# A change to a kernel

A Trainium2 kernel in Tile for eight cores. Each change is traced through the code before it is run; then its result is given, and at the end why.

## The inputs

From the reference program:

~~~python
kernel_name = 'mk_flamingo_gated_d1_seqx_r8_df9345'
~~~

The reference program's inputs, by name, type and shape, before any split over the cores:

~~~text
x: bfloat16 [8, 256, 128]
ctx_1024: bfloat16 [8, 256, 128]
g_xattn: bfloat16 [1]
g_ffn: bfloat16 [1]
L0_xattn_Wq: bfloat16 [128, 128]
L0_xattn_bq: bfloat16 [128]
L0_xattn_Wk: bfloat16 [128, 128]
L0_xattn_bk: bfloat16 [128]
L0_xattn_Wv: bfloat16 [128, 128]
L0_xattn_bv: bfloat16 [128]
L0_xattn_Er: bfloat16 [256, 8]
L0_ffn_gate_w: bfloat16 [15, 128]
L0_ffn_fc1_w: bfloat16 [15, 256, 128]
L0_ffn_fc1_b: bfloat16 [15, 256]
L0_ffn_geglu_mult: bfloat16 [15, 128]
L0_ffn_fc2_w: bfloat16 [15, 128, 128]
L0_ffn_fc2_b: bfloat16 [15, 128]
L0_ffn_s_fc1_w: bfloat16 [512, 128]
L0_ffn_s_fc1_b: bfloat16 [512]
L0_ffn_s_geglu_mult: bfloat16 [256]
L0_ffn_s_fc2_w: bfloat16 [128, 256]
L0_ffn_s_fc2_b: bfloat16 [128]
~~~

## The kernel

This version passes the check below.

~~~python
import concourse.bass as bass
from concourse import mybir
BF = mybir.dt.bfloat16
F32 = mybir.dt.float32
U32 = mybir.dt.uint32
ACT = mybir.ActivationFunctionType
ALU = mybir.AluOpType
AX = mybir.AxisListType
C0 = 4
IPW = 140
BIG = -1.0e30
SCALE = 8.0 ** -0.5
ALL8 = ("core_a", "core_b", "hbm")
def input_shard_spec():
    return {
        "x": (ALL8, None, None),
        "ctx_1024": (ALL8, None, None),
        "L0_ffn_s_fc1_w": (ALL8, None),
        "L0_ffn_s_fc1_b": (ALL8,),
        "L0_ffn_fc2_w": (None, ALL8, None),
        "L0_ffn_s_fc2_w": (ALL8, None),
    }
def kernel(tc, ins, outs):
    nc = tc.nc
    ET = mybir.EngineType
    with (
        tc.sbuf_pool(name="sb", bufs=1) as sb,
        tc.sbuf_pool(name="wk", bufs=3) as wk,
        tc.psum_pool(name="ps", bufs=2) as ps,
        tc.manual_schedule(engines={ET.PE, ET.Activation, ET.DVE, ET.Pool, ET.SP}),
    ):
        _body(nc, tc, ins, outs[0], sb, wk, ps)
def _body(nc, tc, ins, out, sb, wk, ps):
    def T(shape, name, dt=BF):
        return sb.tile(shape, dt, name=name)
    def mtile(shape, dt, name):
        return ps.tile(shape, dt, name=name, tag="m")
    x_sb = T([128, 2, 128], "x_sb")
    ctx_sb = T([128, 2, 128], "ctx_sb")
    ipad = T([128, IPW], "ipad")
    wqkv = T([128, 3, 128], "wqkv")
    wq2 = T([128, 128], "wq2")
    bk = T([128, 1], "bk")
    er = T([128, 2, 8], "er")
    m4 = T([128, 4], "m4")
    m16 = T([128, 16], "m16")
    mask1t = T([128, 16, 32], "mask1")
    ErS = T([128, 3, 384], "ErS")
    gx = T([128, 2], "gx")
    bv_bc = T([128, 128], "bv_bc")
    w1n = T([128, 4, 128], "w1n")
    wsn = T([64, 128], "wsn")
    w2n = T([120, 2, 128], "w2n")
    w2sn = T([16, 2, 128], "w2sn")
    slA = T([128, 64], "slA")
    slB = T([128, 784], "slB")
    GA = T([128, 8, 64], "GA")
    GB = T([128, 8, 784], "GB")
    mu = T([17, 128], "mu")
    gwn = T([16, 128], "gwn")
    fb = T([128, 128], "fb")
    wz = T([128, 256], "wz")
    eps = T([128, 1], "eps", F32)
    xh = T([128, 2, 128], "xh")
    erz = T([128, 2, 544], "erz")
    xT = T([128, 264], "xT")
    V1 = T([128, 2, 16, 9], "V1")
    xh2 = T([128, 2, 128], "xh2")
    comb = T([128, 2, 128], "comb")
    W1 = [T([128, 16, 32], f"W1_{i}") for i in range(8)]
    W2 = [T([128, 16, 11, 4], f"W2_{i}") for i in range(2)]
    PTa = T([128, 16, 256], "PTa")
    PTb = T([128, 16, 128], "PTb")
    qT = T([128, 256], "qT")
    kT = T([128, 256], "kT")
    cT = T([128, 256], "cT")
    wT = T([128, 3, 128], "wT")
    wqR = T([128, 16, 4, 8], "wqR")
    x1 = T([128, 2, 128], "x1", F32)
    xb = T([128, 2, 128], "xb", F32)
    nc.scalar.preload_act_table_set("natural_log_exp_and_others")
    nc.sync.dma_start(x_sb[:], ins["x"][0].rearrange("(p b) d -> p b d", b=2))
    nc.scalar.dma_start(er[:], ins["L0_xattn_Er"][:, :].rearrange("(b p) d -> p b d", p=128))
    nc.sync.dma_start(wqkv[:, 0, :], ins["L0_xattn_Wq"][:, :])
    with nc.allow_non_contiguous_dma(reason="bias columns"):
        nc.scalar.dma_start(wq2[:, 127:128], ins["L0_xattn_bq"][:].rearrange("(p o) -> p o", o=1))
    nc.sync.dma_start(ctx_sb[:], ins["ctx_1024"][0].rearrange("(p b) d -> p b d", b=2))
    nc.scalar.dma_start(wqkv[:, 1, :], ins["L0_xattn_Wk"][:, :])
    nc.sync.dma_start(wqkv[:, 2, :], ins["L0_xattn_Wv"][:, :])
    with nc.allow_non_contiguous_dma(reason="bias columns"):
        nc.sync.dma_start(bk[:], ins["L0_xattn_bk"][:].rearrange("(p o) -> p o", o=1))
    nc.sync.dma_start(wsn[:], ins["L0_ffn_s_fc1_w"][:, :])
    nc.sync.dma_start(w2n[:], ins["L0_ffn_fc2_w"][:, :, :].rearrange("e d f -> (e d) f").rearrange("(k p) f -> p k f", p=120))
    blk = (nc.sync.partition_id() * 15) // 4
    nc.sync.dma_start(w1n[:], ins["L0_ffn_fc1_w"][:, :, :].rearrange("e f d -> (e f) d")[bass.ds(blk * 128, 512), :]
                      .rearrange("(j p) d -> p j d", p=128))
    nc.sync.dma_start(slB[127:128, 0:512],
                      ins["L0_ffn_fc1_b"][:, :].rearrange("(o e) f -> o (e f)", o=1)[:, bass.ds(blk * 128, 512)])
    nc.sync.dma_start(w2sn[:], ins["L0_ffn_s_fc2_w"][:, :].rearrange("d (u f) -> d u f", u=2))
    nc.sync.dma_start(slA[127:128, :], ins["L0_ffn_s_fc1_b"][:].rearrange("(o f) -> o f", o=1))
    nc.sync.dma_start(mu[0:2, :], ins["L0_ffn_s_geglu_mult"][:].rearrange("(t p) -> t p", p=128))
    nc.sync.dma_start(mu[2:17, :], ins["L0_ffn_geglu_mult"][:, :])
    nc.sync.dma_start(gwn[0:15, :], ins["L0_ffn_gate_w"][:, :])
    nc.sync.dma_start(gx[:, 0:1], ins["g_xattn"][:].partition_broadcast(128))
    nc.sync.dma_start(gx[:, 1:2], ins["g_ffn"][:].partition_broadcast(128))
    nc.sync.dma_start(bv_bc[:], ins["L0_xattn_bv"][:].partition_broadcast(128))
    def zero(eng, ap):
        eng.memset(ap.bitcast(U32), 0)
    ident = ipad[:, C0:C0 + 128]
    mask1 = mask1t[:]
    zero(nc.vector, wz[:])
    zero(nc.vector, erz[:].rearrange("p a b -> p (a b)"))
    nc.vector.memset(eps[:], 1e-5)
    nc.vector.memset(xh[:, :, 127:128], 1.0)
    zero(nc.vector, xT[:, 256:264])
    zero(nc.gpsimd, ipad[:])
    nc.gpsimd.affine_select(out=ipad[:], in_=ipad[:], pattern=[[-1, IPW]], compare_op=ALU.not_equal, fill=1.0,
                            base=C0, channel_multiplier=1)
    with nc.allow_low_precision("sums of zeros and one 1"):
        nc.vector.tensor_reduce(m4[:], ident.rearrange("p (s i d) -> p i s d", s=4, i=4), AX.XY, ALU.add)
        nc.vector.tensor_reduce(m16[:], ident.rearrange("p (h d) -> p h d", d=8), AX.X, ALU.add)
    nc.vector.tensor_copy(mask1, m16[:].unsqueeze(2).to_broadcast([128, 16, 32]))
    zero(nc.gpsimd, ErS[:].rearrange("p a b -> p (a b)"))
    nc.gpsimd.affine_select(out=ErS[96:128, :, 256:384], in_=ErS[96:128, :, 256:384], pattern=[[0, 3], [-1, 128]],
                            compare_op=ALU.is_ge, fill=BIG, base=-1, channel_multiplier=1)
    for f in range(2):
        nc.gpsimd.tensor_copy(W2[f][96:128], ident[96:128, 96:100].unsqueeze(1).unsqueeze(1).to_broadcast([32, 16, 11, 4]))
    nc.gpsimd.memset(V1[:, :, :, 8:9], 1.0)
    bk32 = T([128, 1], "bk32", F32)
    nc.gpsimd.tensor_copy(bk32[:], bk[:])
    nc.gpsimd.memset(xh2[:, :, 127:128], 1.0)
    zero(nc.gpsimd, comb[:].rearrange("p a b -> p (a b)"))
    nc.gpsimd.memset(comb[:, :, 15:16], 1.0)
    zero(nc.gpsimd, fb[:])
    nc.gpsimd.dma_start(fb[0:15, :], ins["L0_ffn_fc2_b"][:, :])
    nc.gpsimd.dma_start(fb[15:16, :], ins["L0_ffn_s_fc2_b"][:].rearrange("(o d) -> o d", o=1))
    gws = T([16, 128], "gws")
    nc.gpsimd.tensor_tensor(gws[0:15, :], gwn[0:15, :], gwn[0:15, 127:128].to_broadcast([15, 128]), ALU.subtract)
    S0 = ps.tile([128, 2, 512], F32, name="S0", tag="S")
    def spin(n):
        for _ in range(n):
            nc.tensor.matmul(S0[:, 1, 0:256], wz[:, 0:128], wz[:], start=True, stop=True)
    spin(12)
    def stats(src):
        mv = wk.tile([128, 2, 2], F32, name="mv")
        st = wk.tile([128, 2, 6], F32, name="st")
        for b in range(2):
            nc.vector.bn_stats(st[:, b, :], src[:, b, :])
        for b in range(2):
            nc.vector.bn_aggr(mv[:, b, :], st[:, b, :])
        rs = wk.tile([128, 2], F32, name="rs")
        nc.scalar.activation(rs[:], mv[:, :, 1], ACT.Ln, bias=eps[:])
        nc.scalar.activation(rs[:], rs[:], ACT.Exp, scale=-0.5)
        return mv, rs
    def normed(src, dst, mv, rs):
        for b in range(2):
            nc.vector.tensor_scalar(dst[:, b, 0:127], src[:, b, 0:127], mv[:, b, 0:1], rs[:, b:b + 1],
                                    ALU.subtract, ALU.mult)
    mv1, rs1 = stats(x_sb)
    for b in range(2):
        nc.vector.tensor_copy(
            erz[:, b, :].rearrange("p (i c) -> p i c", c=136)[:, :, 0:128].rearrange(
                "p i (s e) -> p i s e", e=32)[:, :, 0:3, 0:8],
            er[:, b, :].unsqueeze(1).unsqueeze(1).to_broadcast([128, 4, 3, 8]))
    def e_mm(b):
        for i in range(4):
            nc.tensor.matmul(S0[:, 0, 128 * b:128 * b + 132], erz[:, b, 128 * i:128 * i + 128],
                             ipad[:, C0 - i:C0 - i + 132], start=(b == 0 and i == 0), stop=(b == 1 and i == 3),
                             skip_group_check=True)
    e_mm(0)
    nc.vector.tensor_scalar(wq2[:, 0:127], wqkv[:, 0, 0:127], wqkv[:, 0, 127:128], None, ALU.subtract)
    tq = mtile([128, 128], BF, "tq")
    nc.tensor.transpose(tq[:], wq2[:], ident)
    e_mm(1)
    normed(x_sb, xh, mv1, rs1)
    nc.scalar.copy(wT[:, 0, :], tq[:])
    nc.scalar.copy(wqR[:], tq[:].rearrange("p (h d) -> p h d", d=8).unsqueeze(2).to_broadcast([128, 16, 4, 8]))
    t1 = mtile([128, 2, 128], BF, "t1")
    for b in range(2):
        nc.tensor.transpose(t1[:, b, :], xh[:, b, :], ident)
    nc.vector.tensor_copy(xT[:, 0:256].rearrange("d (p b) -> d b p", b=2), t1[:])
    tkc = ps.tile([128, 2, 1024], BF, name="tkc", tag="S")
    for i in range(2):
        nc.tensor.transpose(tkc[:, 0, 128 * i:128 * i + 128], ctx_sb[:, i, :], ident)
    nc.vector.tensor_copy(cT[:].rearrange("d (p b) -> d b p", b=2), tkc[:, 0, 0:256].rearrange("d (b p) -> d b p", b=2))
    nc.tensor.transpose(tkc[:, 1, 0:128], wqkv[:, 1, :], ident)
    nc.scalar.copy(wT[:, 1, :], tkc[:, 1, 0:128])
    spin(1)
    for s in range(3):
        nc.scalar.copy(ErS[32 * s:32 * s + 32, s, 0:260], S0[32 * s:32 * s + 32, 0, 0:260])
    q_ps = mtile([128, 256], F32, "q_ps")
    nc.tensor.matmul(q_ps[:], wT[:, 0, :], xT[:, 0:256], start=True, stop=True)
    nc.vector.tensor_copy(qT[:], q_ps[:])
    def rp_mm(f, hb):
        xv = xT[:, 132 * f:132 * f + 132].rearrange("p (k s i) -> p k s i", s=3, i=4)
        rp = ps.tile([128, 8, 11, 4], F32, name="rp", tag="r")
        for h in range(8):
            for s in range(3):
                nc.tensor.matmul(rp[32 * s:32 * s + 32, h, :, :],
                                 wqR[:, 8 * hb + h, :, :].rearrange("p a b -> p (a b)"),
                                 xv[:, :, s, :], start=True, stop=True)
        return rp
    def build_w2(f, hb, rp):
        nc.vector.tensor_tensor(
            W2[f][0:96, 8 * hb:8 * hb + 8, :, :], rp[0:96],
            m4[0:96].unsqueeze(1).unsqueeze(1).to_broadcast([96, 8, 11, 4]), ALU.mult)
    def build_w1(ic):
        nc.vector.tensor_tensor(
            W1[ic][:], qT[:, 32 * ic:32 * ic + 32].unsqueeze(1).to_broadcast([128, 16, 32]), mask1, ALU.mult)
    build_w1(0)
    rp = rp_mm(0, 0)
    build_w2(0, 0, rp)
    k_ps = mtile([128, 256], F32, "k_ps")
    nc.tensor.matmul(k_ps[:], wT[:, 1, :], cT[:], start=True, stop=True)
    nc.scalar.activation(kT[:], k_ps[:], ACT.Identity, bias=bk32[:])
    build_w1(1)
    rp = rp_mm(0, 1)
    build_w2(0, 1, rp)
    rp10 = rp_mm(1, 0)
    tv = mtile([128, 128], BF, "tv")
    nc.tensor.transpose(tv[:], wqkv[:, 2, :], ident)
    nc.scalar.copy(wT[:, 2, :], tv[:])
    v_ps = mtile([128, 2, 128], F32, "v_ps")
    for b in range(2):
        nc.tensor.matmul(v_ps[:, b, :], cT[:, 128 * b:128 * b + 128], wT[:, 2, :], start=True, stop=True)
    nc.scalar.copy(V1[:, :, :, 0:8], v_ps[:].rearrange("p b (h d) -> p b h d", d=8))
    def score_bank(S, ic, jb):
        nc.tensor.matmul(S, kT[:, 128 * jb:128 * jb + 128], W1[ic][:], start=True, stop=False,
                         skip_group_check=True)
        for gi in range(8):
            g = 8 * ic + gi
            s, slot = g % 3, g // 3
            c0 = 255 - 4 * g + 128 * jb
            nc.tensor.matmul(S[:, :, 4 * gi:4 * gi + 4], ErS[:, s, c0:c0 + 128],
                             W2[slot // 11][:, :, slot % 11, :], start=False,
                             stop=(gi == 7), skip_group_check=True)
    def scores(icp, jb):
        S = ps.tile([128, 2, 16, 32], F32, name="S", tag="S")
        for u in range(2):
            score_bank(S[:, u, :, :], 2 * icp + u, jb)
        pt, i0 = (PTa, 64 * icp) if jb == 0 else (PTb, 64 * icp - 128)
        nc.scalar.activation(
            pt[:, :, i0:i0 + 64].rearrange("p h (u i) -> p u h i", u=2), S[:], ACT.Exp, scale=SCALE)
    scores(0, 0)
    build_w1(2)
    build_w1(3)
    rp11 = rp_mm(1, 1)
    scores(1, 0)
    build_w2(1, 0, rp10)
    build_w2(1, 1, rp11)
    build_w1(4)
    build_w1(5)
    build_w1(6)
    build_w1(7)
    w1s = T([128, 4, 128], "w1s")
    wss = T([64, 128], "wss")
    nc.vector.tensor_tensor(w1s[:], w1n[:], w1n[:, :, 127:128].to_broadcast([128, 4, 128]), ALU.subtract)
    nc.vector.tensor_tensor(wss[:], wsn[:], wsn[:, 127:128].to_broadcast([64, 128]), ALU.subtract)
    scores(2, 0)
    muT = T([128, 17], "muT")
    gT = T([128, 16], "gT")
    tm = mtile([128, 64], BF, "tm")
    tw = mtile([128, 864], BF, "tw")
    nc.tensor.transpose(tm[:, 0:17], mu[:], ident[0:17, 0:17])
    nc.tensor.transpose(tm[:, 32:47], gws[0:15, :], ident[0:15, 0:15])
    for j in range(4):
        nc.tensor.transpose(tw[:, 128 * j:128 * j + 128], w1s[:, j, :], ident)
    nc.tensor.transpose(tw[:, 784:848], wss[:], ident[0:64, 0:64])
    for u in range(2):
        nc.tensor.transpose(tw[:, 512 + 16 * u:528 + 16 * u], w2sn[:, u, :], ident[0:16, 0:16])
        nc.tensor.transpose(tw[:, 544 + 120 * u:664 + 120 * u], w2n[:, u, :], ident[0:120, 0:120])
    nc.vector.tensor_copy(muT[:], tm[:, 0:17])
    nc.vector.tensor_copy(gT[:, 0:15], tm[:, 32:47])
    nc.vector.tensor_copy(slA[0:127, :], tw[0:127, 784:848])
    nc.vector.tensor_copy(slB[0:127, 0:512], tw[0:127, 0:512])
    nc.vector.tensor_tensor(slB[:, 512:784].rearrange("p (u d) -> p u d", d=16),
                            tw[:, 512:784].rearrange("p (u d) -> p u d", d=16),
                            muT[:].unsqueeze(2).to_broadcast([128, 17, 16]), ALU.mult)
    with tc.collective(replica_groups=[list(range(8))], shared_outs=[GA[:], GB[:]], sems=1) as cc:
        (recv,) = cc.sems
        inc = cc.remote_dma_broadcast_einops(GA[:], slA[:], remote_sem=recv, repeat="R p f -> S p R f")
        inc += cc.remote_dma_broadcast_einops(GB[:], slB[:], remote_sem=recv, repeat="R p f -> S p R f")
        cc.wait_inc(recv, inc, acquire=[GA[:], GB[:]])
    scores(3, 0)
    tg = T([128, 2], "tg", F32)
    ta = T([128, 2], "ta", F32)
    tb = T([128, 2], "tb", F32)
    tsg = T([128, 2], "tsg", F32)
    nc.scalar.activation(ta[:], gx[:], ACT.Abs)
    nc.scalar.activation(tsg[:], gx[:], ACT.Sign)
    nc.scalar.activation(ta[:], ta[:], ACT.Exp, scale=-2.0)
    nc.vector.tensor_scalar(tb[:], ta[:], 1.0, None, ALU.add)
    nc.vector.reciprocal(tb[:], tb[:])
    nc.vector.tensor_scalar(ta[:], ta[:], -1.0, 1.0, ALU.mult, ALU.add)
    nc.vector.tensor_tensor(ta[:], ta[:], tb[:], ALU.mult)
    nc.vector.tensor_tensor(tg[:], ta[:], tsg[:], ALU.mult)
    nc.vector.scalar_tensor_tensor(
        xb[:], bv_bc[:].unsqueeze(1).to_broadcast([128, 2, 128]), tg[:, 0:1], x_sb[:], ALU.mult, ALU.add)
    scores(2, 1)
    scores(3, 1)
    def w1T(u, t):
        if u < 2:
            return GA[:].rearrange("p r f -> p (r f)")[:, 256 * t + 128 * u:256 * t + 128 * u + 128]
        k = 2 * (u - 2) + t
        r = max(r for r in range(8) if r * 15 // 4 <= k)
        j = k - r * 15 // 4
        return GB[:, r, 128 * j:128 * j + 128]
    def w2T(u):
        return GB[:, :, 512 + 16 * u:528 + 16 * u]
    def spin2(n):
        wp = ps.tile([128, 512], F32, name="wp", tag="r")
        for _ in range(n):
            nc.tensor.matmul(wp[:, 0:256], wz[:, 0:128], wz[:], start=True, stop=True)
    def weighted_values():
        O = mtile([128, 2, 16, 9], F32, "O")
        for b in range(2):
            for h in range(16):
                nc.tensor.matmul(O[:, b, h, :], PTa[:, h, :].rearrange("j (p b) -> j b p", b=2)[:, b, :],
                                 V1[:, 0, h, :], start=(b == 0 and h == 0), stop=False, skip_group_check=True)
        for b in range(2):
            for h in range(16):
                nc.tensor.matmul(O[64:128, b, h, :], PTb[:, h, :].rearrange("j (p b) -> j b p", b=2)[:, b, :],
                                 V1[:, 1, h, :], start=False, stop=True, skip_group_check=True)
        rec = wk.tile([128, 2, 16], F32, name="rec")
        nc.vector.reciprocal(rec[:], O[:, :, :, 8])
        at = wk.tile([128, 2, 16, 8], F32, name="at")
        nc.vector.scalar_tensor_tensor(
            at[:], O[:, :, :, 0:8], tg[:, 0:1],
            rec[:].unsqueeze(3).to_broadcast([128, 2, 16, 8]), ALU.mult, ALU.mult)
        nc.vector.tensor_tensor(x1[:], at[:].rearrange("p b h d -> p b (h d)"), xb[:], ALU.add)
    x2T = T([128, 256], "x2T")
    combT = T([128, 256], "combT")
    mine = T([128, 2, 128], "mine")
    def moe():
        spin2(20)
        mv, rs = stats(x1)
        normed(x1, xh2, mv, rs)
        t3 = mtile([128, 256], BF, "t3")
        for b in range(2):
            nc.tensor.transpose(t3[:, 128 * b:128 * b + 128], xh2[:, b, :], ident)
        nc.vector.tensor_copy(x2T[:], t3[:])
        groups = [(0, 1)] + [(2 + 2 * i, 3 + 2 * i) for i in range(7)] + [(16,)]
        XG, GE, XC, A, BB = {}, {}, {}, {}, {}
        def pe_xg(k):
            S = ps.tile([128, 2, 2, 256], F32, name="XG", tag="S")
            for t in (1, 0):
                for i, u in enumerate(groups[k]):
                    nc.tensor.matmul(S[:, 1 - t, i, :], w1T(u, t), x2T[:], start=True, stop=True)
            XG[k] = S
        def act_gelu(k):
            n = len(groups[k])
            GE[k] = wk.tile([128, 2, 256], BF, name="ge")
            nc.scalar.activation(GE[k][:, 0:n, :], XG[k][:, 0, 0:n, :], ACT.Gelu)
        def pe_b(k):
            B = ps.tile([128, 4, 256], BF, name="B", tag="r")
            e0 = groups[k][0] - 2
            for e in range(e0, min(15, e0 + 4)):
                for b in range(2):
                    nc.tensor.transpose(B[:, e - e0, 128 * b:128 * b + 128],
                                        comb[:, b, e:e + 1].to_broadcast([128, 128]), ident)
            BB[k], BB[k + 1] = B[:, 0:2, :], B[:, 2:4, :]
        def dve_t(k):
            n = len(groups[k])
            XC[k] = wk.tile([128, 2, 256], BF, name="xc")
            nc.vector.tensor_tensor(XC[k][:, 0:n, :], XG[k][:, 1, 0:n, :], GE[k][:, 0:n, :], ALU.mult)
            if k == 0:
                A[k] = XC[k]
        def dve_a(k):
            n = len(groups[k])
            A[k] = wk.tile([128, 2, 256], BF, name="a")
            nc.vector.tensor_tensor(A[k][:, 0:n, :], XC[k][:, 0:n, :], BB[k][:, 0:n, :], ALU.mult)
        def pe_y(k):
            for i, u in enumerate(groups[k]):
                for b in range(2):
                    nc.tensor.matmul(y[:, b, :], A[k][:, i, 128 * b:128 * b + 128], w2T(u),
                                     start=(k == 0 and i == 0 and b == 0), stop=(k == 8), skip_group_check=True)
        spin2(2)
        lg = mtile([128, 2, 16], F32, "lg")
        for b in range(2):
            nc.tensor.matmul(lg[:, b, 0:15], x2T[:, 128 * b:128 * b + 128], gT[:, 0:15], start=True, stop=True)
        mx = wk.tile([128, 2, 8], F32, name="mx")
        nmx = wk.tile([128, 2], F32, name="nmx")
        ex = wk.tile([128, 2, 15], F32, name="ex")
        em = wk.tile([128, 2, 15], F32, name="em")
        sa = wk.tile([128, 2], F32, name="sa")
        st3 = wk.tile([128, 2], F32, name="st3")
        for b in range(2):
            nc.vector.max(mx[:, b, :], lg[:, b, 0:15])
        nc.vector.tensor_scalar(nmx[:], mx[:, :, 0], -1.0, None, ALU.mult)
        for b in range(2):
            nc.scalar.activation(ex[:, b, :], lg[:, b, 0:15], ACT.Exp, bias=nmx[:, b:b + 1],
                                 accum_out=sa[:, b:b + 1])
        nc.scalar.preload_act_table_set("gelu_and_others")
        pe_xg(0)
        pe_xg(1)
        for b in range(2):
            nc.vector.scalar_tensor_tensor(em[:, b, :], lg[:, b, 0:15], mx[:, b, 2:3], ex[:, b, :],
                                           ALU.is_ge, ALU.mult, accum_out=st3[:, b:b + 1])
        nc.vector.scalar_tensor_tensor(st3[:], sa[:], 1e-20, st3[:], ALU.mult, ALU.add)
        nc.vector.reciprocal(st3[:], st3[:])
        nc.vector.tensor_tensor(comb[:, :, 0:15], em[:], st3[:].unsqueeze(2).to_broadcast([128, 2, 15]), ALU.mult)
        y = mtile([128, 2, 128], F32, "y")
        spin2(6)
        pe_b(1)
        tcm = mtile([128, 256], BF, "tcm")
        for b in range(2):
            nc.tensor.transpose(tcm[:, 128 * b:128 * b + 128], comb[:, b, :], ident)
        pe_b(3)
        for k in range(9):
            act_gelu(k)
            dve_t(k)
            if k >= 2:
                dve_a(k - 1)
            if k == 2:
                nc.vector.tensor_copy(combT[:], tcm[:])
            if k < 7:
                pe_xg(k + 2)
            if k in (3, 5):
                pe_b(k + 2)
            if k == 1:
                pe_y(0)
            if k >= 3:
                pe_y(k - 2)
        dve_a(8)
        pe_y(7)
        for b in range(2):
            nc.tensor.matmul(y[:, b, :], combT[:, 128 * b:128 * b + 128], fb[:], start=False, stop=False,
                             skip_group_check=True)
        pe_y(8)
        nc.vector.scalar_tensor_tensor(mine[:], y[:], tg[:, 1:2], x1[:], ALU.mult, ALU.add)
    weighted_values()
    moe()
    every = T([128, 8, 256], "every")
    with tc.collective(replica_groups=[list(range(8))], shared_outs=[every[:]], sems=1) as cc:
        (recv,) = cc.sems
        inc = cc.remote_dma_broadcast_einops(every[:], mine[:].rearrange("p b d -> p (b d)"), remote_sem=recv,
                                             repeat="R p f -> S p R f")
        cc.wait_inc(recv, inc, acquire=[every[:]])
    nc.sync.dma_start(out[:, :, :].rearrange("r (p b) d -> p r (b d)", b=2), every[:])
~~~

## The check

Each version is built for the chip and then run in the instruction-level simulator with its race detector on. The run must end, and the outputs must be finite and agree with the reference within bounds. A version can fail by a data race, a semaphore race, a deadlock, NaN or inf, wrong values, a read of memory that it has not written, or a refusal by the build. The simulator fills memory that was never written with NaN and refuses most reads of bytes that still belong to an earlier tile. Tile gives a tile its slot at its first write; tiles of one tag take their slots in the order in which the code first writes them, while other ready work may be reordered; a deadlock over slots is found when the kernel is built.

## Change 1, to the kernel above

~~~diff
--- before.py
+++ after.py
@@ -58,7 +58,7 @@
     GB = T([128, 8, 784], "GB")
     mu = T([17, 128], "mu")
     gwn = T([16, 128], "gwn")
-    fb = T([128, 128], "fb")
+    fb = T([128, 4, 128], "fb")
     wz = T([128, 256], "wz")
     eps = T([128, 1], "eps", F32)
     xh = T([128, 2, 128], "xh")
@@ -66,11 +66,11 @@
     xT = T([128, 264], "xT")
     V1 = T([128, 2, 16, 9], "V1")
     xh2 = T([128, 2, 128], "xh2")
-    comb = T([128, 2, 128], "comb")
+    comb = T([128, 2, 16, 32], "comb")
     W1 = [T([128, 16, 32], f"W1_{i}") for i in range(8)]
     W2 = [T([128, 16, 11, 4], f"W2_{i}") for i in range(2)]
     PTa = T([128, 16, 256], "PTa")
-    PTb = T([128, 16, 128], "PTb")
+    PTb = T([128, 16, 256], "PTb")
     qT = T([128, 256], "qT")
     kT = T([128, 256], "kT")
     cT = T([128, 256], "cT")
@@ -126,20 +126,26 @@
     for f in range(2):
         nc.gpsimd.tensor_copy(W2[f][96:128], ident[96:128, 96:100].unsqueeze(1).unsqueeze(1).to_broadcast([32, 16, 11, 4]))
     nc.gpsimd.memset(V1[:, :, :, 8:9], 1.0)
+    zero(nc.gpsimd, PTb[:, :, 0:128])
     bk32 = T([128, 1], "bk32", F32)
     nc.gpsimd.tensor_copy(bk32[:], bk[:])
     nc.gpsimd.memset(xh2[:, :, 127:128], 1.0)
-    zero(nc.gpsimd, comb[:].rearrange("p a b -> p (a b)"))
-    nc.gpsimd.memset(comb[:, :, 15:16], 1.0)
-    zero(nc.gpsimd, fb[:])
-    nc.gpsimd.dma_start(fb[0:15, :], ins["L0_ffn_fc2_b"][:, :])
-    nc.gpsimd.dma_start(fb[15:16, :], ins["L0_ffn_s_fc2_b"][:].rearrange("(o d) -> o d", o=1))
+    zero(nc.gpsimd, comb[:].rearrange("p a b c -> p (a b c)"))
+    nc.gpsimd.memset(comb[:, :, 15, 0:1], 1.0)
+    zero(nc.gpsimd, fb[:].rearrange("p a b -> p (a b)"))
+    for j in range(4):
+        n = min(4, 15 - 4 * j)
+        nc.gpsimd.dma_start(fb[0:32 * n:32, j, :], ins["L0_ffn_fc2_b"][4 * j:4 * j + n, :])
+    nc.gpsimd.dma_start(fb[96:97, 3, :], ins["L0_ffn_s_fc2_b"][:].rearrange("(o d) -> o d", o=1))
     gws = T([16, 128], "gws")
     nc.gpsimd.tensor_tensor(gws[0:15, :], gwn[0:15, :], gwn[0:15, 127:128].to_broadcast([15, 128]), ALU.subtract)
-    S0 = ps.tile([128, 2, 512], F32, name="S0", tag="S")
+    def stile(shape, name, dt=F32):
+        return ps.tile(shape, dt, name=name, tag="S", bufs=4)
+    S0 = stile([128, 512], "S0")
+    wp0 = stile([128, 256], "wp0")
     def spin(n):
         for _ in range(n):
-            nc.tensor.matmul(S0[:, 1, 0:256], wz[:, 0:128], wz[:], start=True, stop=True)
+            nc.tensor.matmul(wp0[:], wz[:, 0:128], wz[:], start=True, stop=True)
     spin(12)
     def stats(src):
         mv = wk.tile([128, 2, 2], F32, name="mv")
@@ -152,10 +158,10 @@
         nc.scalar.activation(rs[:], mv[:, :, 1], ACT.Ln, bias=eps[:])
         nc.scalar.activation(rs[:], rs[:], ACT.Exp, scale=-0.5)
         return mv, rs
-    def normed(src, dst, mv, rs):
-        for b in range(2):
-            nc.vector.tensor_scalar(dst[:, b, 0:127], src[:, b, 0:127], mv[:, b, 0:1], rs[:, b:b + 1],
-                                    ALU.subtract, ALU.mult)
+    def normed(src, dst, mv, rs, eng1=nc.vector):
+        for b in range(2):
+            (eng1 if b else nc.vector).tensor_scalar(
+                dst[:, b, 0:127], src[:, b, 0:127], mv[:, b, 0:1], rs[:, b:b + 1], ALU.subtract, ALU.mult)
     mv1, rs1 = stats(x_sb)
     for b in range(2):
         nc.vector.tensor_copy(
@@ -164,7 +170,7 @@
             er[:, b, :].unsqueeze(1).unsqueeze(1).to_broadcast([128, 4, 3, 8]))
     def e_mm(b):
         for i in range(4):
-            nc.tensor.matmul(S0[:, 0, 128 * b:128 * b + 132], erz[:, b, 128 * i:128 * i + 128],
+            nc.tensor.matmul(S0[:, 128 * b:128 * b + 132], erz[:, b, 128 * i:128 * i + 128],
                              ipad[:, C0 - i:C0 - i + 132], start=(b == 0 and i == 0), stop=(b == 1 and i == 3),
                              skip_group_check=True)
     e_mm(0)
@@ -179,15 +185,16 @@
     for b in range(2):
         nc.tensor.transpose(t1[:, b, :], xh[:, b, :], ident)
     nc.vector.tensor_copy(xT[:, 0:256].rearrange("d (p b) -> d b p", b=2), t1[:])
-    tkc = ps.tile([128, 2, 1024], BF, name="tkc", tag="S")
+    tc_ = stile([128, 2, 128], "tc_", BF)
     for i in range(2):
-        nc.tensor.transpose(tkc[:, 0, 128 * i:128 * i + 128], ctx_sb[:, i, :], ident)
-    nc.vector.tensor_copy(cT[:].rearrange("d (p b) -> d b p", b=2), tkc[:, 0, 0:256].rearrange("d (b p) -> d b p", b=2))
-    nc.tensor.transpose(tkc[:, 1, 0:128], wqkv[:, 1, :], ident)
-    nc.scalar.copy(wT[:, 1, :], tkc[:, 1, 0:128])
+        nc.tensor.transpose(tc_[:, i, :], ctx_sb[:, i, :], ident)
+    tk = stile([128, 128], "tk", BF)
+    nc.tensor.transpose(tk[:], wqkv[:, 1, :], ident)
+    nc.vector.tensor_copy(cT[:].rearrange("d (p b) -> d b p", b=2), tc_[:])
+    nc.scalar.copy(wT[:, 1, :], tk[:])
     spin(1)
     for s in range(3):
-        nc.scalar.copy(ErS[32 * s:32 * s + 32, s, 0:260], S0[32 * s:32 * s + 32, 0, 0:260])
+        nc.scalar.copy(ErS[32 * s:32 * s + 32, s, 0:260], S0[32 * s:32 * s + 32, 0:260])
     q_ps = mtile([128, 256], F32, "q_ps")
     nc.tensor.matmul(q_ps[:], wT[:, 0, :], xT[:, 0:256], start=True, stop=True)
     nc.vector.tensor_copy(qT[:], q_ps[:])
@@ -204,8 +211,8 @@
         nc.vector.tensor_tensor(
             W2[f][0:96, 8 * hb:8 * hb + 8, :, :], rp[0:96],
             m4[0:96].unsqueeze(1).unsqueeze(1).to_broadcast([96, 8, 11, 4]), ALU.mult)
-    def build_w1(ic):
-        nc.vector.tensor_tensor(
+    def build_w1(ic, eng=nc.vector):
+        eng.tensor_tensor(
             W1[ic][:], qT[:, 32 * ic:32 * ic + 32].unsqueeze(1).to_broadcast([128, 16, 32]), mask1, ALU.mult)
     build_w1(0)
     rp = rp_mm(0, 0)
@@ -216,17 +223,15 @@
     build_w1(1)
     rp = rp_mm(0, 1)
     build_w2(0, 1, rp)
-    rp10 = rp_mm(1, 0)
     tv = mtile([128, 128], BF, "tv")
     nc.tensor.transpose(tv[:], wqkv[:, 2, :], ident)
     nc.scalar.copy(wT[:, 2, :], tv[:])
-    v_ps = mtile([128, 2, 128], F32, "v_ps")
-    for b in range(2):
-        nc.tensor.matmul(v_ps[:, b, :], cT[:, 128 * b:128 * b + 128], wT[:, 2, :], start=True, stop=True)
-    nc.scalar.copy(V1[:, :, :, 0:8], v_ps[:].rearrange("p b (h d) -> p b h d", d=8))
-    def score_bank(S, ic, jb):
-        nc.tensor.matmul(S, kT[:, 128 * jb:128 * jb + 128], W1[ic][:], start=True, stop=False,
+    def qk(ic, jb):
+        S = stile([128, 16, 32], "S")
+        nc.tensor.matmul(S[:], kT[:, 128 * jb:128 * jb + 128], W1[ic][:], start=True, stop=False,
                          skip_group_check=True)
+        return S
+    def rel_exp(S, ic, jb):
         for gi in range(8):
             g = 8 * ic + gi
             s, slot = g % 3, g // 3
@@ -234,29 +239,36 @@
             nc.tensor.matmul(S[:, :, 4 * gi:4 * gi + 4], ErS[:, s, c0:c0 + 128],
                              W2[slot // 11][:, :, slot % 11, :], start=False,
                              stop=(gi == 7), skip_group_check=True)
-    def scores(icp, jb):
-        S = ps.tile([128, 2, 16, 32], F32, name="S", tag="S")
-        for u in range(2):
-            score_bank(S[:, u, :, :], 2 * icp + u, jb)
-        pt, i0 = (PTa, 64 * icp) if jb == 0 else (PTb, 64 * icp - 128)
-        nc.scalar.activation(
-            pt[:, :, i0:i0 + 64].rearrange("p h (u i) -> p u h i", u=2), S[:], ACT.Exp, scale=SCALE)
-    scores(0, 0)
+        pt = PTa if jb == 0 else PTb
+        nc.scalar.activation(pt[:, :, 32 * ic:32 * ic + 32], S[:], ACT.Exp, scale=SCALE)
+    def scores(ic, jb):
+        rel_exp(qk(ic, jb), ic, jb)
+    S00 = qk(0, 0)
+    v_ps = mtile([128, 2, 128], F32, "v_ps")
+    for b in range(2):
+        nc.tensor.matmul(v_ps[:, b, :], cT[:, 128 * b:128 * b + 128], wT[:, 2, :], start=True, stop=True)
+    nc.scalar.copy(V1[:, :, :, 0:8], v_ps[:].rearrange("p b (h d) -> p b h d", d=8))
+    rp10 = rp_mm(1, 0)
+    S10 = qk(1, 0)
+    rel_exp(S00, 0, 0)
+    rel_exp(S10, 1, 0)
     build_w1(2)
     build_w1(3)
     rp11 = rp_mm(1, 1)
-    scores(1, 0)
+    scores(2, 0)
+    scores(3, 0)
     build_w2(1, 0, rp10)
     build_w2(1, 1, rp11)
     build_w1(4)
-    build_w1(5)
-    build_w1(6)
-    build_w1(7)
+    build_w1(5, nc.gpsimd)
+    build_w1(6, nc.gpsimd)
+    build_w1(7, nc.gpsimd)
     w1s = T([128, 4, 128], "w1s")
     wss = T([64, 128], "wss")
     nc.vector.tensor_tensor(w1s[:], w1n[:], w1n[:, :, 127:128].to_broadcast([128, 4, 128]), ALU.subtract)
     nc.vector.tensor_tensor(wss[:], wsn[:], wsn[:, 127:128].to_broadcast([64, 128]), ALU.subtract)
-    scores(2, 0)
+    scores(4, 0)
+    scores(5, 0)
     muT = T([128, 17], "muT")
     gT = T([128, 16], "gT")
     tm = mtile([128, 64], BF, "tm")
@@ -281,7 +293,8 @@
         inc = cc.remote_dma_broadcast_einops(GA[:], slA[:], remote_sem=recv, repeat="R p f -> S p R f")
         inc += cc.remote_dma_broadcast_einops(GB[:], slB[:], remote_sem=recv, repeat="R p f -> S p R f")
         cc.wait_inc(recv, inc, acquire=[GA[:], GB[:]])
-    scores(3, 0)
+    scores(6, 0)
+    scores(7, 0)
     tg = T([128, 2], "tg", F32)
     ta = T([128, 2], "ta", F32)
     tb = T([128, 2], "tb", F32)
@@ -296,8 +309,10 @@
     nc.vector.tensor_tensor(tg[:], ta[:], tsg[:], ALU.mult)
     nc.vector.scalar_tensor_tensor(
         xb[:], bv_bc[:].unsqueeze(1).to_broadcast([128, 2, 128]), tg[:, 0:1], x_sb[:], ALU.mult, ALU.add)
-    scores(2, 1)
-    scores(3, 1)
+    scores(4, 1)
+    scores(5, 1)
+    scores(6, 1)
+    scores(7, 1)
     def w1T(u, t):
         if u < 2:
             return GA[:].rearrange("p r f -> p (r f)")[:, 256 * t + 128 * u:256 * t + 128 * u + 128]
@@ -319,7 +334,7 @@
                                  V1[:, 0, h, :], start=(b == 0 and h == 0), stop=False, skip_group_check=True)
         for b in range(2):
             for h in range(16):
-                nc.tensor.matmul(O[64:128, b, h, :], PTb[:, h, :].rearrange("j (p b) -> j b p", b=2)[:, b, :],
+                nc.tensor.matmul(O[:, b, h, :], PTb[:, h, :].rearrange("j (p b) -> j b p", b=2)[:, b, :],
                                  V1[:, 1, h, :], start=False, stop=True, skip_group_check=True)
         rec = wk.tile([128, 2, 16], F32, name="rec")
         nc.vector.reciprocal(rec[:], O[:, :, :, 8])
@@ -329,46 +344,40 @@
             rec[:].unsqueeze(3).to_broadcast([128, 2, 16, 8]), ALU.mult, ALU.mult)
         nc.vector.tensor_tensor(x1[:], at[:].rearrange("p b h d -> p b (h d)"), xb[:], ALU.add)
     x2T = T([128, 256], "x2T")
-    combT = T([128, 256], "combT")
+    combT = T([128, 4, 256], "combT")
     mine = T([128, 2, 128], "mine")
+    Bsb = T([128, 16, 256], "Bsb")
     def moe():
         spin2(20)
         mv, rs = stats(x1)
-        normed(x1, xh2, mv, rs)
+        normed(x1, xh2, mv, rs, nc.gpsimd)
         t3 = mtile([128, 256], BF, "t3")
         for b in range(2):
             nc.tensor.transpose(t3[:, 128 * b:128 * b + 128], xh2[:, b, :], ident)
         nc.vector.tensor_copy(x2T[:], t3[:])
         groups = [(0, 1)] + [(2 + 2 * i, 3 + 2 * i) for i in range(7)] + [(16,)]
-        XG, GE, XC, A, BB = {}, {}, {}, {}, {}
+        X, G, GE, XC, A = {}, {}, {}, {}, {}
         def pe_xg(k):
-            S = ps.tile([128, 2, 2, 256], F32, name="XG", tag="S")
-            for t in (1, 0):
+            G[k] = stile([128, 2, 256], "G")
+            X[k] = stile([128, 2, 256], "X")
+            for t, dst in ((1, G[k]), (0, X[k])):
                 for i, u in enumerate(groups[k]):
-                    nc.tensor.matmul(S[:, 1 - t, i, :], w1T(u, t), x2T[:], start=True, stop=True)
-            XG[k] = S
+                    nc.tensor.matmul(dst[:, i, :], w1T(u, t), x2T[:], start=True, stop=True)
         def act_gelu(k):
             n = len(groups[k])
             GE[k] = wk.tile([128, 2, 256], BF, name="ge")
-            nc.scalar.activation(GE[k][:, 0:n, :], XG[k][:, 0, 0:n, :], ACT.Gelu)
-        def pe_b(k):
-            B = ps.tile([128, 4, 256], BF, name="B", tag="r")
-            e0 = groups[k][0] - 2
-            for e in range(e0, min(15, e0 + 4)):
-                for b in range(2):
-                    nc.tensor.transpose(B[:, e - e0, 128 * b:128 * b + 128],
-                                        comb[:, b, e:e + 1].to_broadcast([128, 128]), ident)
-            BB[k], BB[k + 1] = B[:, 0:2, :], B[:, 2:4, :]
+            nc.scalar.activation(GE[k][:, 0:n, :], G[k][:, 0:n, :], ACT.Gelu)
         def dve_t(k):
             n = len(groups[k])
-            XC[k] = wk.tile([128, 2, 256], BF, name="xc")
-            nc.vector.tensor_tensor(XC[k][:, 0:n, :], XG[k][:, 1, 0:n, :], GE[k][:, 0:n, :], ALU.mult)
+            XC[k] = wk.tile([128, 2, 256], BF, name="xc", bufs=9)
+            nc.vector.tensor_tensor(XC[k][:, 0:n, :], X[k][:, 0:n, :], GE[k][:, 0:n, :], ALU.mult)
             if k == 0:
                 A[k] = XC[k]
-        def dve_a(k):
+        def mul_a(k, eng=nc.vector):
             n = len(groups[k])
-            A[k] = wk.tile([128, 2, 256], BF, name="a")
-            nc.vector.tensor_tensor(A[k][:, 0:n, :], XC[k][:, 0:n, :], BB[k][:, 0:n, :], ALU.mult)
+            e = groups[k][0] - 2
+            A[k] = wk.tile([128, 2, 256], BF, name="a", bufs=8)
+            eng.tensor_tensor(A[k][:, 0:n, :], XC[k][:, 0:n, :], Bsb[:, e:e + n, :], ALU.mult)
         def pe_y(k):
             for i, u in enumerate(groups[k]):
                 for b in range(2):
@@ -398,35 +407,34 @@
                                            ALU.is_ge, ALU.mult, accum_out=st3[:, b:b + 1])
         nc.vector.scalar_tensor_tensor(st3[:], sa[:], 1e-20, st3[:], ALU.mult, ALU.add)
         nc.vector.reciprocal(st3[:], st3[:])
-        nc.vector.tensor_tensor(comb[:, :, 0:15], em[:], st3[:].unsqueeze(2).to_broadcast([128, 2, 15]), ALU.mult)
+        nc.vector.tensor_tensor(comb[:, :, 0:15, 0], em[:], st3[:].unsqueeze(2).to_broadcast([128, 2, 15]), ALU.mult)
         y = mtile([128, 2, 128], F32, "y")
-        spin2(6)
-        pe_b(1)
-        tcm = mtile([128, 256], BF, "tcm")
-        for b in range(2):
-            nc.tensor.transpose(tcm[:, 128 * b:128 * b + 128], comb[:, b, :], ident)
-        pe_b(3)
+        for jj in range(2):
+            tcm = ps.tile([128, 2, 256], BF, name="tcm", tag="r")
+            for j in range(2):
+                for b in range(2):
+                    nc.tensor.transpose(
+                        tcm[:, j, 128 * b:128 * b + 128],
+                        comb[:, b, :, :].rearrange("p e c -> p (e c)")[:, 256 * jj + 128 * j:256 * jj + 128 * j + 128], ident)
+            nc.vector.tensor_copy(combT[:, 2 * jj:2 * jj + 2, :], tcm[:])
+        for j in range(4):
+            for q in range(4):
+                if 4 * j + q < 15:
+                    nc.gpsimd.partition_broadcast(Bsb[:, 4 * j + q, :], combT[32 * q:32 * q + 1, j, :])
         for k in range(9):
             act_gelu(k)
             dve_t(k)
-            if k >= 2:
-                dve_a(k - 1)
-            if k == 2:
-                nc.vector.tensor_copy(combT[:], tcm[:])
             if k < 7:
                 pe_xg(k + 2)
-            if k in (3, 5):
-                pe_b(k + 2)
-            if k == 1:
+            if k == 0:
                 pe_y(0)
-            if k >= 3:
-                pe_y(k - 2)
-        dve_a(8)
-        pe_y(7)
-        for b in range(2):
-            nc.tensor.matmul(y[:, b, :], combT[:, 128 * b:128 * b + 128], fb[:], start=False, stop=False,
-                             skip_group_check=True)
-        pe_y(8)
+                for j in range(4):
+                    for b in range(2):
+                        nc.tensor.matmul(y[:, b, :], combT[:, j, 128 * b:128 * b + 128], fb[:, j, :], start=False,
+                                         stop=False, skip_group_check=True)
+        for k in range(1, 9):
+            mul_a(k)
+            pe_y(k)
         nc.vector.scalar_tensor_tensor(mine[:], y[:], tg[:, 1:2], x1[:], ALU.mult, ALU.add)
     weighted_values()
     moe()
~~~

### Trace

1. The hunks, in order.
 - `fb` becomes [128,4,128], `comb` [128,2,16,32] and `PTb` [128,16,256].
 - Pool zeroes `PTb[:, :, 0:128]`, and the memsets of `comb` and `fb` are reshaped. `fb` is filled by DMAs to partitions of step 32.
 - PSUM tag "S" changes to four one-bank tiles (`stile`). `S0` is split into `S0` and `wp0`, and `tkc` into `tc_` and `tk`.
 - `normed` and `build_w1` take an engine argument. Pool gets half of the second norm and `W1` 5 to 7.
 - `scores` works on one `ic` at a time, split into `qk` and `rel_exp`. `v_ps` and `rp10` move.
 - The `PTb` matmuls write all of `O`.
 - In `moe`, `XG` becomes `G` and `X`. `pe_b` goes and `Bsb` comes, filled by `partition_broadcast`. `combT` becomes [128,4,256], `tcm` moves to tag "r", and `xc` and `a` get 9 and 8 buffers.

2. PSUM space. Tag "m" has 2 slots of one bank. Tag "r" has 2 slots: `rp` is 8·11·4·4 = 1408 B, and `tcm` is 2·256·2 = 1024 B. Tag "S" has 4 slots: `S` is 16·32·4 = 2048 B, and `G` and `X` are 2·256·4 = 2048 B. The sum is 8 banks, which the core has. SBUF grows by about 30 KiB on a kernel near 100 KiB, far from the limit.

3. Does the order of tag "S" close a cycle? First writes come as `wp0` (`spin(12)`), `S0` (`e_mm(0)`), `tc_`, `tk`: four slots.
 - `S00` then needs one back. `wp0` ends at `spin(1)`, earlier on PE, and nothing reads it. `tc_` ends at the `cT` copy, `tk` at the `wT` copy, and `S0` at the three `ErS` copies. All of these stand before `qk(0, 0)` in code and wait on no later tile.
 - `S00` and `S10` are open together and use two slots. `rel_exp(S00, 0, 0)` frees the first, and each later `scores` call opens one tile and closes it. No cycle.

4. Tags "m" and "r". `v_ps` follows `tv` and takes the slot of `k_ps`, freed by the `kT` activation. `rp10` waits for `build_w2(0, 0, rp)`, and `rp11` for `build_w2(0, 1, rp)`; both stand earlier on DVE. In `moe` the order on "r" is `wp`, `wp`, `tcm`, `tcm`, and the `wp` tiles have no reader. On "m" it is `O`, `t3`, `lg`, `y`; `y` takes the slot of `t3`, read by the `x2T` copy. Closed.

5. Does a score read `W1` or `W2` before its writer? For ic=3, g is 24 to 31 and slot reaches 10, so only `W2[0]` is read. For ic=4, g=33 gives slot 11, `W2[1]`, and `scores(4, 0)` stands after both `build_w2(1, ...)`. `W1[2]` and `W1[3]` precede `scores(2, 0)`. `W1[5]` to `W1[7]` come from Pool, with `qT` and `mask1` in SBUF and bf16 throughout, so no PSUM operand reaches Pool. Tile waits on those writes.

6. Accumulation in `S`. `qk` has start=True over the whole bank, and the eight rel matmuls add to 4-column slices with start=False. Another group between `qk(0, 0)` and its rel part would have to share its bank to clear its bits. `v_ps`, `rp10` and `S10` hold other banks, and two live tiles never share one.

7. `PTb`. The exponentials for ic=4..7 fill columns 128 to 255, and `zero(nc.gpsimd, PTb[:, :, 0:128])` fills 0 to 127, so every byte has a writer. The rearranged column p covers i = 2p+b. For p below 64 the zeros add nothing; for p=64 and above it is the old data. `O[:, b, h, :]` adds onto bits set by the `PTa` matmuls. The bitcast to U32 acts on a strided pattern whose last run is 128 bf16, 64 words, with even strides: representable exactly.

8. `comb` and `combT`. Expert e lies at column 32e of 512. Block j holds e = 4j+q at column 32q, so the transpose puts it on partition 32q. First trip: jj=0, j=0 gives columns 0:128 into `combT[:, 0]`. Last: jj=1, j=1 gives 384:512 into `combT[:, 3]`. Expert 15, the constant 1, lands on partition 96 of block 3. All other rows are zeroed.

9. `fb`. For j=0, n=4: partitions 0, 32, 64, 96 take rows 0 to 3. For j=3, n=3: partitions 0, 32, 64 take rows 12 to 14, and `fb[96:97, 3, :]` takes the shared bias. This matches step 8. A partition step of 32 stands in dim 0 of a DMA; the Trainium skill's DMA page faults steps of whole partitions only in later dims, and the SBUF page's one-row rule for dim 0 names compute engines.

10. `partition_broadcast(Bsb[:, 4 * j + q, :], combT[32 * q:32 * q + 1, j, :])`. It runs on Pool, SBUF to SBUF, from a start at 0, 32, 64 or 96. Cross-partition movement is Pool's work by the Trainium skill's GPSIMD page; it does not say which source partitions this instruction accepts or whether a library must be active. Experts 0 to 14 are all written. Reads go to e=1..14 at most: k=1 reads 0:2, k=4 reads 6:8, k=8 reads 14:15. The first bound should read 0 to 14. All covered, and the readers are DVE, so Tile orders them.

11. The `moe` loop. `pe_xg(0)` and `pe_xg(1)` fill the four slots. At k=0, `act_gelu(0)` frees `G[0]`, `dve_t(0)` frees `X[0]`, and `pe_xg(2)` takes them. At k=4, group 6 takes those of group 4; at k=6, `pe_xg(8)` is the last. `xc` needs 9 live tiles and has 9 slots; `a` needs 8 and has 8, so holding them until the second loop blocks nothing. DVE copies `combT` before `dve_t(0)`, and PE issues both `tcm` groups before `pe_xg(2)`: consistent.

12. `y`. `pe_y(0)` starts the bank with i=0, b=0; b=1 finds clear bits and overwrites. The eight bias matmuls and `pe_y(1)` to `pe_y(8)` then add. The sum has the same terms as before.

13. `normed` on Pool for b=1 reads `x1`, `mv` and `rs`, all in SBUF, and writes `xh2[:, 1, 0:127]`; column 127 has its memset. ACT on `G` and DVE on `X` use separate banks.

14. Forecast. Indices, slots, bits and writers close. The riskiest new access is the Pool broadcast from partitions 32, 64 and 96; its data are written by the `combT` copy, and its operands are in SBUF at quadrant starts. The remaining doubt is a refusal of that instruction or of the stepped DMA. A pass is the likelier result.

Verdict before the run: it passes the check (chance of passing: 66 in 100).

### Result

The version passed the check.

## Why change 1 passed

A near version was refused by the build:

~~~text
ValueError: I-714: neuron-cc cannot compile the DMA traced at kernel.py:474. Its destination access pattern on Bsb_567 is [[256, 8], [3840, 128], [1, 256]] ([step, count] in elements, after Bass reshaped it to match the other side), starting at element 0. Dim 0 has a step of 256, but dim 0 on SB visits partitions, which are 3840 elements apart in this tensor. To stay inside one partition, make that partition dim 0 with a count of 1 and put the steps in later dims, for example tile[p : p + 1, :].rearrange("o (a b) -> o a b", b=...). To visit several partitions, step a multiple of 3840 elements, or issue one DMA for each step of dim 0.
~~~

From that version to this one (the hunks that bear on the fault; one other is left out):

~~~diff
--- before.py
+++ after.py
@@ -67,5 +67,5 @@
     V1 = T([128, 2, 16, 9], "V1")
     xh2 = T([128, 2, 128], "xh2")
-    comb = T([128, 2, 128], "comb")
+    comb = T([128, 2, 16, 32], "comb")
     W1 = [T([128, 16, 32], f"W1_{i}") for i in range(8)]
     W2 = [T([128, 16, 11, 4], f"W2_{i}") for i in range(2)]
@@ -131,9 +131,11 @@
     nc.gpsimd.tensor_copy(bk32[:], bk[:])
     nc.gpsimd.memset(xh2[:, :, 127:128], 1.0)
-    zero(nc.gpsimd, comb[:].rearrange("p a b -> p (a b)"))
-    nc.gpsimd.memset(comb[:, :, 15:16], 1.0)
-    zero(nc.gpsimd, fb[:])
-    nc.gpsimd.dma_start(fb[0:15, :], ins["L0_ffn_fc2_b"][:, :])
-    nc.gpsimd.dma_start(fb[15:16, :], ins["L0_ffn_s_fc2_b"][:].rearrange("(o d) -> o d", o=1))
+    zero(nc.gpsimd, comb[:].rearrange("p a b c -> p (a b c)"))
+    nc.gpsimd.memset(comb[:, :, 15, 0:1], 1.0)
+    zero(nc.gpsimd, fb[:].rearrange("p a b -> p (a b)"))
+    for j in range(4):
+        n = min(4, 15 - 4 * j)
+        nc.gpsimd.dma_start(fb[0:32 * n:32, j, :], ins["L0_ffn_fc2_b"][4 * j:4 * j + n, :])
+    nc.gpsimd.dma_start(fb[96:97, 3, :], ins["L0_ffn_s_fc2_b"][:].rearrange("(o d) -> o d", o=1))
     gws = T([16, 128], "gws")
     nc.gpsimd.tensor_tensor(gws[0:15, :], gwn[0:15, :], gwn[0:15, 127:128].to_broadcast([15, 128]), ALU.subtract)
@@ -343,7 +345,7 @@
         nc.vector.tensor_tensor(x1[:], at[:].rearrange("p b h d -> p b (h d)"), xb[:], ALU.add)
     x2T = T([128, 256], "x2T")
-    combT = T([128, 256], "combT")
+    combT = T([128, 4, 256], "combT")
     mine = T([128, 2, 128], "mine")
-    Bsb = T([128, 15, 256], "Bsb")
+    Bsb = T([128, 16, 256], "Bsb")
     def moe():
         spin2(20)
@@ -406,14 +408,18 @@
         nc.vector.scalar_tensor_tensor(st3[:], sa[:], 1e-20, st3[:], ALU.mult, ALU.add)
         nc.vector.reciprocal(st3[:], st3[:])
-        nc.vector.tensor_tensor(comb[:, :, 0:15], em[:], st3[:].unsqueeze(2).to_broadcast([128, 2, 15]), ALU.mult)
+        nc.vector.tensor_tensor(comb[:, :, 0:15, 0], em[:], st3[:].unsqueeze(2).to_broadcast([128, 2, 15]), ALU.mult)
         y = mtile([128, 2, 128], F32, "y")
-        tcm = mtile([128, 256], BF, "tcm")
-        for b in range(2):
-            nc.tensor.transpose(tcm[:, 128 * b:128 * b + 128], comb[:, b, :], ident)
-        nc.vector.tensor_copy(combT[:], tcm[:])
-        for e0, e1 in ((0, 8), (8, 15)):
-            nc.sync.dma_start(
-                Bsb[:, e0:e1, :].rearrange("p e t -> e p t"),
-                combT[e0:e1, :].unsqueeze(1).to_broadcast([e1 - e0, 128, 256]))
+        for jj in range(2):
+            tcm = ps.tile([128, 2, 256], BF, name="tcm", tag="r")
+            for j in range(2):
+                for b in range(2):
+                    nc.tensor.transpose(
+                        tcm[:, j, 128 * b:128 * b + 128],
+                        comb[:, b, :, :].rearrange("p e c -> p (e c)")[:, 256 * jj + 128 * j:256 * jj + 128 * j + 128], ident)
+            nc.vector.tensor_copy(combT[:, 2 * jj:2 * jj + 2, :], tcm[:])
+        for j in range(4):
+            for q in range(4):
+                if 4 * j + q < 15:
+                    nc.gpsimd.partition_broadcast(Bsb[:, 4 * j + q, :], combT[32 * q:32 * q + 1, j, :])
         for k in range(9):
             act_gelu(k)
@@ -423,7 +429,8 @@
             if k == 0:
                 pe_y(0)
-                for b in range(2):
-                    nc.tensor.matmul(y[:, b, :], combT[:, 128 * b:128 * b + 128], fb[:], start=False, stop=False,
-                                     skip_group_check=True)
+                for j in range(4):
+                    for b in range(2):
+                        nc.tensor.matmul(y[:, b, :], combT[:, j, 128 * b:128 * b + 128], fb[:, j, :], start=False,
+                                         stop=False, skip_group_check=True)
         for k in range(1, 9):
             mul_a(k)
~~~

The near version broke where each expert's combine row is spread to all 128 partitions of `Bsb`.

The near version did this with a DMA into `Bsb[:, e0:e1, :].rearrange("p e t -> e p t")`. Its `Bsb` row was 15·256 = 3840 elements. The message's pattern `[[256, 8], [3840, 128], [1, 256]]` is that view for experts 0 to 7: the expert step came first and the partition step second. The message states the rule: dim 0 on SB visits partitions, so its step must be a multiple of the row. The Trainium skill's DMA page agrees that the partition comes from dim 0 only.

The passing version writes `Bsb` with `nc.gpsimd.partition_broadcast(Bsb[:, 4 * j + q, :], combT[32 * q:32 * q + 1, j, :])`. The destination keeps partitions in dim 0, and there is one instruction per expert, so no DMA carries a transposed view of `Bsb`.

The source rows must then lie where that line reads them. `comb[:, :, 0:15, 0]` puts expert e at flat column 32e. The transposes of the four 128-column blocks, eight in all over b, therefore put expert 4j+q on partition 32q of `combT[:, j, :]`. `fb[0:32 * n:32, j, :]` places the bias rows to match, and its partition step stays in dim 0. The bias sum runs over the same four blocks. Experts 0 to 14 are all written before `mul_a` reads them.

The trace in hindsight. Steps 8 to 10 decided it: they followed expert 4j+q through `comb`, `combT`, `fb` and `Bsb`, and every count agrees.

Step 11 is false at "`xc` needs 9 live tiles" and "`a` needs 8". Nine `xc` tiles are made, but `XC[0]` is last read by `pe_y(0)` in trip 0, so eight wait for the second loop. Each `a` tile is read by `pe_y(k)` in the trip that makes it, so eight need not be live at once. The conclusion that nothing blocks stands.

Step 10 first gave the bound as "e=1..14" and corrected it itself to 0 to 14.

Step 2's SBUF sizes are too high: by the printed tile shapes the growth is about 27 KiB per partition on a kernel of under 80 KiB. Its conclusion stands.

The pass settles, for build and simulator, step 14's two doubts: the Pool broadcast from partitions 32, 64 and 96, and the DMA with partition step 32. A run on a chip is not run.

To carry over. When rows are spread over all partitions, check that the destination pattern keeps the partition step in dim 0, and follow each row's source partition through the transpose and every operand paired with it.
